# A change to a kernel

A Trainium2 kernel in Tile for eight cores. Each change is traced through the code before it is run; then its result is given, and at the end why.

## The inputs

From the reference program:

~~~python
kernel_name = 'mk_flamingo_gated_d1_seqx_r4_33381a'
~~~

The reference program's inputs, by name, type and shape, before any split over the cores:

~~~text
x: bfloat16 [8, 512, 256]
ctx_1024: bfloat16 [8, 512, 256]
g_xattn: bfloat16 [1]
g_ffn: bfloat16 [1]
L0_xattn_Wq: bfloat16 [256, 256]
L0_xattn_bq: bfloat16 [256]
L0_xattn_Wk: bfloat16 [256, 256]
L0_xattn_bk: bfloat16 [256]
L0_xattn_Wv: bfloat16 [256, 256]
L0_xattn_bv: bfloat16 [256]
L0_xattn_Wo: bfloat16 [256, 256]
L0_xattn_bo: bfloat16 [256]
L0_ffn_gate_w: bfloat16 [8, 256]
L0_ffn_gate_b: bfloat16 [8]
L0_ffn_expert_w: bfloat16 [8, 256, 256]
L0_ffn_expert_b: bfloat16 [8, 256]
~~~

## The kernel

This version passes the check below.

~~~python
import heapq
from contextlib import ExitStack
import concourse.bass as bass
import concourse.tile as tile
from concourse import mybir
from concourse.libnrt import ArmIdentity, get_dma_mask_from_physical
BF = mybir.dt.bfloat16
F32 = mybir.dt.float32
I32 = mybir.dt.int32
U32 = mybir.dt.uint32
ACTF = mybir.ActivationFunctionType
ALU = mybir.AluOpType
AX = mybir.AxisListType
ARMS = 256
GROUPS = [list(range(8))]
def input_shard_spec():
    b = ("core_a", "core_b", "hbm")
    return {"x": (b, None, None), "ctx_1024": (b, None, None)}
def kernel(tc, ins, outs):
    with ExitStack() as es:
        Kernel(tc, ins, outs, es).build()
HOP = {"P": 200, "A": 230, "V": 140, "G": 100, "D": 0}
class Op:
    def __init__(self, name, eng, ns, deps, fn, takes=0, frees=(), at=0):
        self.name, self.eng, self.ns, self.deps, self.fn = name, eng, ns, deps, fn
        self.takes, self.frees, self.at = takes, frees, at
        self.rank = 0
def list_schedule(ops, banks):
    by = {o.name: o for o in ops}
    for o in reversed(ops):
        if o.name.startswith("mo1.") and "mo0.%d" % (int(o.name[4:]) + 1) in by:
            nxt = by["mo0.%d" % (int(o.name[4:]) + 1)]
            o.rank = max(o.rank, nxt.rank + nxt.ns + 1500)
        for d in o.deps:
            p = by[d]
            p.rank = max(p.rank, o.rank + o.ns + HOP[p.eng])
    end, free_at, todo, order, now = {}, {}, list(ops), [], 0
    held = 0
    releases = []
    while todo:
        while releases and releases[0][0] <= now:
            held -= heapq.heappop(releases)[1]
        started = False
        for eng in {o.eng for o in todo}:
            if free_at.get(eng, 0) > now:
                continue
            ready = [o for o in todo if o.eng == eng and o.at <= now and held + o.takes <= banks
                     and all(d in end and end[d] + HOP[by[d].eng] - (60 if by[d].eng == eng else 0) * (eng != "P")
                             - (HOP["P"] if by[d].eng == eng == "P" else 0) <= now for d in o.deps)]
            if not ready:
                continue
            o = max(ready, key=lambda o: o.rank)
            todo.remove(o)
            order.append((now, o))
            end[o.name] = now + o.ns
            free_at[eng] = now + o.ns
            held += o.takes
            for f in o.frees:
                heapq.heappush(releases, (now + o.ns, f))
            started = True
        if not started:
            now += 10
    return order
class Kernel:
    def __init__(self, tc, ins, outs, es):
        self.tc, self.nc, self.ins, self.out = tc, tc.nc, ins, outs[0]
        self.cst = es.enter_context(tc.tile_pool(name="cst", bufs=1))
        self.wrk = es.enter_context(tc.tile_pool(name="wrk", bufs=4))
        self.psum = es.enter_context(tc.tile_pool(name="psum", bufs=BANKS, space=bass.MemoryType.PSUM))
        self.junk = es.enter_context(tc.tile_pool(name="junk", bufs=1, space=bass.MemoryType.PSUM))
        self.ops = []
        self.tmp = {}
    def const(self, name, shape, dtype=BF):
        tile_ = self.cst.tile(shape, dtype, name=name)
        setattr(self, name, tile_)
        return tile_
    def bank(self, key, shape, dtype=F32):
        self.tmp[key] = self.psum.tile(shape, dtype, name="ps")
        return self.tmp[key]
    def work(self, key, shape, dtype=BF):
        self.tmp[key] = self.wrk.tile(shape, dtype, name=key.split(".")[0])
        return self.tmp[key]
    def op(self, name, eng, ns, deps, fn, **kw):
        self.ops.append(Op(name, eng, ns, deps, fn, **kw))
    def build(self):
        tc, nc = self.tc, self.nc
        E = mybir.EngineType
        with tc.manual_schedule(engines={E.PE, E.Activation, E.DVE, E.Pool, E.SP}):
            self.loads()
            self.prepare_ops()
            for t in range(4):
                self.tile_ops(t)
            for at in (*FORCED, *range(*FILL)):
                self.op("fill.%d" % at, "P", 250, (), self.filler, at=at)
                self.ops[-1].rank = 10**6 * (at in FORCED)
            order = list_schedule(self.ops, BANKS)
            cc, es = None, ExitStack()
            with es:
                for now, o in order:
                    if o.eng == "D":
                        if cc is None:
                            cc = es.enter_context(
                                tc.collective(replica_groups=GROUPS, shared_outs=[self.recv[:]], sems=4))
                        o.fn(cc)
                    else:
                        o.fn()
    def filler(self):
        self.nc.tensor.matmul(out=self.pw[:], lhsT=self.warm[:, 0:128], rhs=self.warm[:], start=True, stop=True)
    def send(self, cc, t):
        nc, out = self.nc, self.out
        send_tile(self.tc, cc, t, self.recv, self.y)
        nc.sync.dma_start(out=out[0, 128 * t:128 * t + 128, :], in_=self.y[:, t])
        nc.sync.dma_start(out=out[1:8, 128 * t:128 * t + 128, :].rearrange("r p d -> p r d"),
                          in_=self.recv[:, t, 1:8])
    def loads(self):
        nc, ins, const = self.nc, self.ins, self.const
        V, S, P, T = nc.vector, nc.scalar, nc.gpsimd, nc.tensor
        x_sb = const("x_sb", [128, 4, 256])
        for h, eng in enumerate((nc.sync, S)):
            eng.dma_start(out=x_sb[:, 2 * h:2 * h + 2],
                          in_=ins["x"][0, 256 * h:256 * h + 256].rearrange("(t p) d -> p t d", p=128))
        cT = const("cT", [128, 2, 512])
        nc.sync.dma_start_transpose(out=cT[:], in_=ins["ctx_1024"][0])
        self.wt = {}
        for n in ("k", "q", "v", "o"):
            self.wt[n] = const("wt_" + n, [128, 2, 256])
            nc.sync.dma_start_transpose(out=self.wt[n][:], in_=ins["L0_xattn_W" + n][:, :])
        ewT = const("ewT", [128, 2, 8, 256])
        for e in range(0, 8, 2):
            nc.sync.dma_start_transpose(
                out=ewT[:, :, e:e + 2, :].rearrange("p c e o -> p c (e o)"),
                in_=ins["L0_ffn_expert_w"][e:e + 2].rearrange("e o h -> (e o) h"))
        ident = const("ident", [128, 128])
        V.memset(ident[:], 0.0)
        P.affine_select(out=ident[:], in_=ident[:], pattern=[[-1, 128]], compare_op=ALU.not_equal,
                        fill=1.0, base=0, channel_multiplier=1)
        warm = const("warm", [128, 512])
        V.memset(warm[:], 0.0)
        ones = const("ones", [1, 128])
        V.memset(ones[:], 1.0)
        gcol, bqc, bvc = const("gcol", [128, 2]), const("bqc", [128, 2]), const("bvc", [128, 2])
        rows, gw_sb, eb_sb = const("rows", [1, 264]), const("gw_sb", [8, 256]), const("eb_sb", [8, 256])
        pmi, pmb, pm = const("pmi", [128, 1], I32), const("pmb", [128, 1], I32), const("pm", [128, 2], F32)
        P.iota(pmi[:], pattern=[[0, 1]], base=0, channel_multiplier=1)
        iot = const("iot", [128, 2, 8], U32)
        P.iota(iot[:], pattern=[[0, 2], [1, 8]], base=0, channel_multiplier=0)
        with nc.allow_non_contiguous_dma("bias vectors as columns"):
            P.dma_start(out=bqc[:], in_=ins["L0_xattn_bq"][:].rearrange("(c p) -> p c", p=128))
            S.dma_start(out=bvc[:], in_=ins["L0_xattn_bv"][:].rearrange("(c p) -> p c", p=128))
            P.dma_start(out=gcol[:, 0:1], in_=ins["g_xattn"][:].partition_broadcast(128))
            P.dma_start(out=gcol[:, 1:2], in_=ins["g_ffn"][:].partition_broadcast(128))
        P.dma_start(out=rows[:, 0:256], in_=ins["L0_xattn_bo"][None, :])
        mask = const("mask", [128, 64])
        V.memset(mask[:], 1.0)
        nhalf = const("nhalf", [128, 2], F32)
        V.memset(nhalf[:], -0.5)
        V.tensor_scalar(out=pmb[:], in0=pmi[:], scalar1=4, scalar2=1, op0=ALU.logical_shift_right, op1=ALU.bitwise_and)
        V.tensor_scalar(out=pm[:, 1:2], in0=pmb[:], scalar1=0.25, scalar2=None, op0=ALU.mult)
        V.tensor_scalar(out=pm[:, 0:1], in0=pmb[:], scalar1=-0.25, scalar2=0.25, op0=ALU.mult, op1=ALU.add)
        kT = const("kT", [128, 2, 576])
        V.memset(kT[:, :, 0:64], 0.0)
        vxo, vxe = const("vxo", [128, 4, 16, 17]), const("vxe", [128, 4, 16, 17])
        V.memset(vxo[:, :, :, 16:17], 1.0)
        V.memset(vxe[0:64, 0, :, :], 0.0)
        const("recv", [128, 4, 8, 256])
        const("xT", [128, 2, 512])
        const("qx", [128, 2, 2, 512])
        const("y", [128, 4, 256])
        const("tg", [128, 2], F32)
        const("bqm", [128, 2, 2], F32)
        const("mv1", [128, 4, 2], F32)
        const("rs1", [128, 4], F32)
        const("brow", [1, 256])
        const("wto", [128, 2, 256])
        const("gwt", [128, 2, 8])
        S.activation(out=self.tg[:, 0:1], in_=nhalf[:, 0:1], func=ACTF.Exp)
        self.pw = self.junk.tile([128, 512], F32, name="pw")
        for _ in range(8):
            self.filler()
    def prepare_ops(self):
        nc, op, tmp = self.nc, self.op, self.tmp
        V, S, P, T = nc.vector, nc.scalar, nc.gpsimd, nc.tensor
        x_sb, mv, rs = self.x_sb, self.mv1, self.rs1
        for h in range(2):
            for t in (2 * h, 2 * h + 1):
                def bn(t=t):
                    st = self.work("st1.%d" % t, [128, 6], F32)
                    V.bn_stats(out=st[:], in_=x_sb[:, t])
                def ag(t=t):
                    V.bn_aggr(out=mv[:, t], in_=tmp["st1.%d" % t][:])
                op("bn1.%d" % t, "V", 335, (), bn, at=2700 + 350 * h)
                op("ag1.%d" % t, "V", 75, ("bn1.%d" % t,), ag)
            def ad(h=h):
                V.tensor_scalar(out=rs[:, 2 * h:2 * h + 2], in0=mv[:, 2 * h:2 * h + 2, 1], scalar1=1e-5, scalar2=None,
                                op0=ALU.add)
            def pw(h=h):
                P.tensor_tensor(out=rs[:, 2 * h:2 * h + 2], in0=rs[:, 2 * h:2 * h + 2], in1=self.nhalf[:], op=ALU.pow)
            op("ad1.%d" % h, "V", 70, ("ag1.%d" % (2 * h), "ag1.%d" % (2 * h + 1)), ad)
            op("pw1.%d" % h, "G", 664, ("ad1.%d" % h,), pw)
            for t in (2 * h, 2 * h + 1):
                def xn(t=t):
                    o = self.work("xn.%d" % t, [128, 256])
                    V.tensor_scalar(out=o[:], in0=x_sb[:, t], scalar1=mv[:, t, 0:1], scalar2=rs[:, t:t + 1],
                                    op0=ALU.subtract, op1=ALU.mult)
                def tr(t=t):
                    self.transposes("pxt.%d" % t, tmp["xn.%d" % t])
                def cp(t=t):
                    S.copy(out=self.xT[:, :, 128 * t:128 * t + 128], in_=tmp["pxt.%d" % t][:])
                op("xn1.%d" % t, "V", 256, ("pw1.%d" % h,), xn)
                op("tr1.%d" % t, "P", 120, ("xn1.%d" % t,), tr, takes=1)
                op("cp1.%d" % t, "A", 264, ("tr1.%d" % t,), cp, frees=(1,))
        for co in range(2):
            def km(co=co):
                pk = self.bank("pk.%d" % co, [128, 512])
                for ci in range(2):
                    T.matmul(out=pk[:], lhsT=self.wt["k"][:, ci, 128 * co:128 * co + 128], rhs=self.cT[:, ci, :],
                             start=(ci == 0), stop=(ci == 1))
            def kc(co=co):
                S.copy(out=self.kT[:, co, 64:576], in_=tmp["pk.%d" % co][:])
            op("km.%d" % co, "P", 640, (), km, takes=1, at=4700)
            op("kc.%d" % co, "A", 478, ("km.%d" % co,), kc, frees=(1,))
        def bqm():
            for r in range(2):
                V.tensor_scalar(out=self.bqm[:, r, :], in0=self.bqc[:], scalar1=self.pm[:, r:r + 1], scalar2=None,
                                op0=ALU.mult)
        op("bqm", "V", 260, (), bqm, at=4300)
        for h in range(2):
            hs = slice(256 * h, 256 * h + 256)
            for co in range(2):
                def qm(h=h, hs=hs, co=co):
                    pq = self.bank("pq.%d%d" % (h, co), [128, 256])
                    for ci in range(2):
                        T.matmul(out=pq[:], lhsT=self.wt["q"][:, ci, 128 * co:128 * co + 128], rhs=self.xT[:, ci, hs],
                                 start=(ci == 0), stop=(ci == 1))
                def qa(h=h, hs=hs, co=co):
                    pq = tmp["pq.%d%d" % (h, co)]
                    for r in range(2):
                        out, sc, bi = self.qx[:, co, r, hs], self.pm[:, r:r + 1], self.bqm[:, r, co:co + 1]
                        if co == 0:
                            S.activation(out=out, in_=pq[:], func=ACTF.Identity, scale=sc, bias=bi)
                        else:
                            V.tensor_scalar(out=out, in0=pq[:], scalar1=sc, scalar2=bi, op0=ALU.mult, op1=ALU.add)
                op("qm.%d%d" % (h, co), "P", 250, ("cp1.%d" % (2 * h), "cp1.%d" % (2 * h + 1)), qm, takes=1, at=5900)
                op("qa.%d%d" % (h, co), "A" if co == 0 else "V", 900, ("qm.%d%d" % (h, co), "bqm"), qa, frees=(1,))
        for m in range(4):
            def vm(m=m):
                pv = self.bank("pv.%d" % m, [128, 256])
                for ci in range(2):
                    T.matmul(out=pv[:], lhsT=self.cT[:, ci, 128 * m:128 * m + 128], rhs=self.wt["v"][:, ci, :],
                             start=(ci == 0), stop=(ci == 1))
            def vc(m=m):
                V.tensor_copy(out=self.vxo[:, m, :, 0:16], in_=tmp["pv.%d" % m][:].rearrange("p (h d) -> p h d", h=16))
            op("vm.%d" % m, "P", 250, (), vm, takes=1, at=6900)
            op("vc.%d" % m, "V", 335, ("vm.%d" % m,), vc, frees=(1,))
        for h in range(2):
            def shift(h=h):
                a, b = 2 * h, 2 * h + 2
                P.dma_start(out=self.vxe[64:128, a:b], in_=self.vxo[0:64, a:b])
                lo, hi = (0, 1) if h == 0 else (1, 3)
                P.dma_start(out=self.vxe[0:64, lo + 1:hi + 1], in_=self.vxo[64:128, lo:hi])
            op("vs.%d" % h, "G", 1000, ("vc.%d" % (2 * h), "vc.%d" % (2 * h + 1)), shift)
        def masks():
            mask = self.mask
            P.affine_select(out=mask[0:64, :], in_=mask[0:64, :], pattern=[[-1, 64]], compare_op=ALU.is_ge,
                            fill=0.0, base=0, channel_multiplier=1)
            P.affine_select(out=mask[64:128, :], in_=mask[64:128, :], pattern=[[1, 64]], compare_op=ALU.is_ge,
                            fill=0.0, base=0, channel_multiplier=-1)
        def late_dma():
            P.dma_start(out=self.gw_sb[:], in_=self.ins["L0_ffn_gate_w"][:, :])
            P.dma_start(out=self.rows[:, 256:264], in_=self.ins["L0_ffn_gate_b"][None, :])
            P.dma_start(out=self.eb_sb[:], in_=self.ins["L0_ffn_expert_b"][:, :])
        op("masks", "G", 370, ("pw1.1",), masks)
        op("late", "G", 1500, ("vs.1",), late_dma)
        for t in range(4):
            for r in range(0, 8, 2):
                def clear(t=t, r=r):
                    P.memset(self.recv[:, t, r:r + 2].rearrange("p r d -> p (r d)").bitcast(F32), 0.0)
                op("clear.%d%d" % (t, r), "G", 241, ("late",), clear)
        def brow_m():
            pc = self.bank("pc", [1, 256])
            for r in range(2):
                T.matmul(out=pc[:], lhsT=self.bvc[:, r:r + 1], rhs=self.wt["o"][:, r, :], start=(r == 0), stop=False)
            T.matmul(out=pc[:], lhsT=self.ones[:, 0:1], rhs=self.rows[:, 0:256], start=False, stop=True)
        def brow_c():
            V.tensor_scalar(out=self.brow[:], in0=tmp["pc"][:], scalar1=self.tg[0:1, 0:1], scalar2=None, op0=ALU.mult)
            V.tensor_scalar(out=self.wto[:], in0=self.wt["o"][:], scalar1=self.tg[:, 0:1], scalar2=None, op0=ALU.mult)
        def gw_m():
            pg = self.bank("pg", [128, 2, 8], BF)
            for c in range(2):
                T.transpose(out=pg[:, c, :], in_=self.gw_sb[:, 128 * c:128 * c + 128], identity=self.ident[0:8, 0:8])
        def gw_c():
            V.tensor_copy(out=self.gwt[:], in_=tmp["pg"][:])
        def tanh():
            S.activation(out=self.tg[:], in_=self.gcol[:], func=ACTF.Tanh)
        op("tanh", "A", 95, (), tanh, at=4800)
        op("brm", "P", 400, (), brow_m, takes=1, at=8200)
        op("brc", "V", 680, ("brm", "tanh"), brow_c, frees=(1,))
        op("gwm", "P", 100, ("late",), gw_m, takes=1, at=13500)
        op("gwc", "V", 80, ("gwm",), gw_c, frees=(1,))
    def transposes(self, key, src):
        p = self.bank(key, [128, 2, 128], BF)
        for c in range(2):
            self.nc.tensor.transpose(out=p[:, c, :], in_=src[:, 128 * c:128 * c + 128], identity=self.ident[:])
    def tile_ops(self, t):
        nc, tmp = self.nc, self.tmp
        V, S, P, T = nc.vector, nc.scalar, nc.gpsimd, nc.tensor
        k = lambda s: "%s.%d" % (s, t)
        h = t // 2
        def op(name, eng, ns, deps, fn, **kw):
            self.op(k(name), eng, ns, tuple(d[1:] if d[0] == "@" else d if "." in d else k(d) for d in deps), fn, **kw)
        for j in range(4):
            def sm(j=j):
                ps = self.bank(k("s%d" % j), [128, 2, 2, 2, 64])
                for hg in range(2):
                    for b in range(2):
                        w = 2 * t + b
                        T.matmul(out=ps[:, hg, b], lhsT=self.kT[32 * j:32 * j + 32, hg, 64 * w:64 * w + 128],
                                 rhs=self.qx[32 * j:32 * j + 32, hg, :, 64 * w:64 * w + 64], start=True, stop=True)
            def ex(j=j):
                pT = self.work(k("pT%d" % j), [128, 2, 2, 2, 64])
                S.activation(out=pT[:], in_=tmp[k("s%d" % j)][:], func=ACTF.Exp)
            def mk(j=j):
                pv = tmp[k("pT%d" % j)][:].rearrange("p g b r q -> p (g b r) q")
                eng = P if (t, j) in POOL_MASKS else V
                eng.tensor_tensor(out=pv, in0=pv, in1=self.mask[:].unsqueeze(1).broadcast_to([128, 8, 64]),
                                  op=ALU.mult)
            op("sm%d" % j, "P", 290, ("qa.%d0" % h, "qa.%d1" % h, "kc.0", "kc.1"), sm, takes=1)
            op("ex%d" % j, "A", 478, ("sm%d" % j,), ex, frees=(1,))
            if (t, j) in POOL_MASKS:
                op("mk%d" % j, "G", 1107, ("ex%d" % j, "@masks"), mk)
            else:
                op("mk%d" % j, "V", 335, ("ex%d" % j, "@masks"), mk)
        def av():
            po = self.bank(k("po"), [128, 2, 10, 17])
            for h8 in range(8):
                j, r = divmod(h8, 2)
                for b in (1, 0):
                    vx = self.vxo if b else self.vxe
                    for hg in range(2):
                        n = 3 if hg == 0 or h8 < 6 else 8 - h8
                        T.matmul(out=po[64 * hg:64 * hg + 64, b, h8:h8 + n, :].rearrange("p h d -> p (h d)"),
                                 lhsT=tmp[k("pT%d" % j)][:, hg, b, r, :],
                                 rhs=vx[:, t, 8 * hg + h8:8 * hg + h8 + n, :].rearrange("p h d -> p (h d)"),
                                 start=True, stop=True)
        def rd():
            V.reciprocal(out=self.work(k("rd"), [128, 2, 8, 1], F32)[:], in_=tmp[k("po")][:, :, 0:8, 16:17])
        def on():
            V.tensor_tensor(out=self.work(k("on"), [128, 2, 8, 16])[:], in0=tmp[k("po")][:, :, 0:8, 0:16],
                            in1=tmp[k("rd")][:].broadcast_to([128, 2, 8, 16]), op=ALU.mult)
        op("av", "P", 1000, ("mk0", "mk1", "mk2", "mk3", "vs.%d" % h), av, takes=1)
        op("rd", "V", 165, ("av",), rd)
        op("on", "V", 335, ("rd",), on, frees=(1,))
        def to():
            pot = self.bank(k("pot"), [128, 2, 2, 64], BF)
            for b in range(2):
                T.transpose(out=pot[:, b].rearrange("p r q -> p (r q)"),
                            in_=tmp[k("on")][:, b].rearrange("p a d -> p (a d)"), identity=self.ident[:])
        def oc():
            oT = self.work(k("oT"), [128, 2, 2, 64])
            S.copy(out=oT[:].rearrange("p r b q -> p b r q"), in_=tmp[k("pot")][:])
        op("to", "P", 120, ("on",), to, takes=1)
        op("oc", "A", 264, ("to",), oc, frees=(1,))
        def wo():
            pa = self.bank(k("pa"), [128, 256])
            T.matmul(out=pa[:], lhsT=self.ident[:], rhs=self.x_sb[:, t, :], start=True, stop=False)
            T.matmul(out=pa[:], lhsT=self.ones[:, :], rhs=self.brow[:], start=False, stop=False)
            for r in range(2):
                T.matmul(out=pa[:], lhsT=tmp[k("oT")][:, r].rearrange("p b q -> p (b q)"), rhs=self.wto[:, r, :],
                         start=False, stop=(r == 1))
        def bn():
            V.bn_stats(out=self.work(k("st"), [128, 6], F32)[:], in_=tmp[k("pa")][:])
        def xc():
            S.copy(out=self.work(k("x1"), [128, 256], F32)[:], in_=tmp[k("pa")][:])
        def ag():
            V.bn_aggr(out=self.work(k("mv"), [128, 2], F32)[:], in_=tmp[k("st")][:])
        def ad():
            V.tensor_scalar(out=self.work(k("rs"), [128, 1], F32)[:], in0=tmp[k("mv")][:, 1:2], scalar1=1e-5,
                            scalar2=None, op0=ALU.add)
        def pw():
            P.tensor_tensor(out=tmp[k("rs")][:], in0=tmp[k("rs")][:], in1=self.nhalf[:, 0:1], op=ALU.pow)
        def xn():
            V.tensor_scalar(out=self.work(k("xn"), [128, 256])[:], in0=tmp[k("x1")][:], scalar1=tmp[k("mv")][:, 0:1],
                            scalar2=tmp[k("rs")][:], op0=ALU.subtract, op1=ALU.mult)
        op("wo", "P", 500, ("oc", "@brc"), wo, takes=1)
        op("bn", "V", 335, ("wo",), bn)
        op("xc", "A", 264, ("bn",), xc, frees=(1,))
        op("ag", "V", 75, ("bn",), ag)
        op("ad", "V", 70, ("ag",), ad)
        op("pw", "G", 505, ("ad",), pw)
        op("xn", "V", 323, ("pw", "xc"), xn)
        def tx():
            self.transposes(k("px"), tmp[k("xn")])
        def tc_():
            S.copy(out=self.work(k("xT2"), [128, 2, 128])[:], in_=tmp[k("px")][:])
        op("tx", "P", 120, ("xn",), tx, takes=1)
        op("tc", "A", 264, ("tx",), tc_, frees=(1,))
        def lg():
            pl = self.bank(k("pl"), [128, 8])
            for c in range(2):
                T.matmul(out=pl[:], lhsT=tmp[k("xT2")][:, c, :], rhs=self.gwt[:, c, :], start=(c == 0), stop=False)
            T.matmul(out=pl[:], lhsT=self.ones[:, :], rhs=self.rows[:, 256:264], start=False, stop=True)
        def nm():
            pl = tmp[k("pl")]
            V.tensor_reduce(out=self.work(k("nm"), [128, 1], F32)[:], in_=pl[:], axis=AX.X, op=ALU.max, negate=True)
            V.max(out=self.work(k("m8"), [128, 8], F32)[:], in_=pl[:])
        def mi():
            V.max_index(out=self.work(k("i8"), [128, 8], U32)[:], in_max=tmp[k("m8")][:], in_values=tmp[k("pl")][:])
        def ex():
            self.work(k("sx"), [128, 1], F32)
            S.activation(out=self.work(k("ex"), [128, 8], F32)[:], in_=tmp[k("pl")][:], func=ACTF.Exp,
                         bias=tmp[k("nm")][:], accum_out=tmp[k("sx")][:])
        def oh():
            V.tensor_tensor(out=self.work(k("oh"), [128, 2, 8], F32)[:], in0=self.iot[:],
                            in1=tmp[k("i8")][:, 0:2].unsqueeze(2).broadcast_to([128, 2, 8]), op=ALU.is_equal)
        def mm():
            V.tensor_tensor(out=self.work(k("mk"), [128, 8], F32)[:], in0=tmp[k("oh")][:, 0], in1=tmp[k("oh")][:, 1],
                            op=ALU.add)
        def rc():
            V.reciprocal(out=tmp[k("sx")][:], in_=tmp[k("sx")][:])
        def gt():
            V.scalar_tensor_tensor(out=self.work(k("gt"), [128, 8])[:], in0=tmp[k("ex")][:], scalar=tmp[k("sx")][:],
                                   in1=tmp[k("mk")][:], op0=ALU.mult, op1=ALU.mult)
        op("lg", "P", 150, ("tc", "@gwc"), lg, takes=1)
        op("nm", "V", 150, ("lg",), nm)
        op("mi", "V", 77, ("nm",), mi)
        op("exg", "A", 250, ("mi",), ex, frees=(1,))
        op("oh", "V", 85, ("mi",), oh)
        op("mm", "V", 77, ("oh",), mm)
        op("rc", "V", 75, ("exg",), rc)
        op("gt", "V", 138, ("rc", "mm"), gt)
        for q in range(2):
            def gb(q=q):
                pgb = self.bank(k("pgb%d" % q), [128, 4, 128])
                for e in range(4):
                    T.matmul(out=pgb[:, e, :], lhsT=tmp[k("gt")][:, 4 * q + e:4 * q + e + 1].broadcast_to([128, 128]),
                             rhs=self.ident[:], start=True, stop=True)
            def gc(q=q):
                S.copy(out=self.work(k("gbc%d" % q), [128, 4, 128])[:], in_=tmp[k("pgb%d" % q)][:])
            def xs(q=q):
                V.tensor_tensor(out=self.work(k("xs%d" % q), [128, 2, 4, 128])[:],
                                in0=tmp[k("gbc%d" % q)][:].unsqueeze(1).broadcast_to([128, 2, 4, 128]),
                                in1=tmp[k("xT2")][:].unsqueeze(2).broadcast_to([128, 2, 4, 128]), op=ALU.mult)
            op("gb%d" % q, "P", 260, ("gt",), gb, takes=1)
            op("gc%d" % q, "A", 478, ("gb%d" % q,), gc, frees=(1,))
            op("xs%d" % q, "V", 602, ("gc%d" % q,), xs)
        def gm():
            pgt = self.bank(k("pgt"), [8, 128])
            T.matmul(out=pgt[:], lhsT=tmp[k("gt")][:], rhs=self.ident[:], start=True, stop=True)
        def gtc():
            S.copy(out=self.work(k("gT"), [8, 128])[:], in_=tmp[k("pgt")][:])
        op("gm", "P", 70, ("gt",), gm, takes=1)
        op("gtc", "A", 158, ("gm",), gtc, frees=(1,))
        def mo(q):
            if q == 0:
                pm = self.bank(k("pm"), [128, 256])
            pm = tmp[k("pm")]
            for e in range(4 * q, 4 * q + 4):
                for c in range(2):
                    T.matmul(out=pm[:], lhsT=tmp[k("xs%d" % q)][:, c, e % 4, :], rhs=self.ewT[:, c, e, :],
                             start=(q == 0 and e == 0 and c == 0), stop=False)
            if q == 1:
                T.matmul(out=pm[:], lhsT=tmp[k("gT")][:], rhs=self.eb_sb[:], start=False, stop=True)
        def yy():
            V.scalar_tensor_tensor(out=self.y[:, t, :], in0=tmp[k("pm")][:], scalar=self.tg[:, 1:2],
                                   in1=tmp[k("x1")][:], op0=ALU.mult, op1=ALU.add)
        op("mo0", "P", 1000, ("xs0",), lambda: mo(0), takes=1)
        op("mo1", "P", 1130, ("xs1", "mo0", "gtc"), lambda: mo(1))
        op("y", "V", 396, ("mo1",), yy, frees=(1,))
        op("send", "D", 600, ("y",), lambda cc: self.send(cc, t))
BANKS = 7
POOL_MASKS = ((1, 3), (2, 3), (3, 3))
FORCED = (9850, 10150, 10450, 11050, 12150, 12650, 13150, 13650)
FILL = (14000, 24000, 1000)
def send_tile(tc, cc, t, recv, y_sb):
    where = {(k // 128, ArmIdentity(k, n=ARMS).logical): ArmIdentity(k, n=ARMS).pa for k in range(ARMS)}
    for arm in tc.SwitchCoreId([mybir.EngineType.Pool], n=ARMS):
        me = arm.logical % 8
        if me == 0:
            cc.wait_entry_barrier(synchronizes=[recv[:, t]])
            inc = 0
            for r in range(1, 8):
                inc += engines(where[int(arm) // 128, arm.logical + r], arm.pa).bit_count()
            cc.wait_inc(cc.sems[t], inc, acquire=[recv[:, t]])
        else:
            root = where[int(arm) // 128, arm.logical - me]
            assert root.rid == arm.pa.rid
            cc.remote_dma(recv[:, t, me, :], y_sb[:, t, :], remote_sem=cc.sems[t], pid=root.pnc,
                          routing_id=root.rid, dma_engine_mask=engines(arm.pa, root))
def engines(src, dst):
    return get_dma_mask_from_physical(src.phys, dst.phys)
~~~

## The check

Each version is built for the chip and then run in the instruction-level simulator with its race detector on. The run must end, and the outputs must be finite and agree with the reference within bounds. A version can fail by a data race, a semaphore race, a deadlock, NaN or inf, wrong values, a read of memory that it has not written, or a refusal by the build. The simulator fills memory that was never written with NaN and refuses most reads of bytes that still belong to an earlier tile. Tile gives a tile its slot at its first write; tiles of one tag take their slots in the order in which the code first writes them, while other ready work may be reordered; a deadlock over slots is found when the kernel is built. The race detector takes semaphore waits and drains, with what follows from them, as order. Queue order serves between TensorE's matmuls and transposes, except in the row-tile case below; on another engine it does not order a compute instruction's write after an earlier compute instruction's read, whatever the distance. It also counts as data races, when nothing orders them, two engines on one PSUM bank and 32-partition quadrant, reads included; two matmuls from different row tiles of one tiling mode into one bank and quadrant; and two Pool instructions in which different Q7 cores both read or both write the same 16 partitions, the cores being counted from each operand's start partition. A wait on an engine's compute instruction covers its earlier compute instructions. Most reads of SBUF or PSUM bytes last written under another tensor's name are refused, padding included.

## Change 1, to the kernel above

~~~diff
--- before.py
+++ after.py
@@ -19,7 +19,7 @@
 def kernel(tc, ins, outs):
     with ExitStack() as es:
         Kernel(tc, ins, outs, es).build()
-HOP = {"P": 200, "A": 230, "V": 140, "G": 100, "D": 0}
+HOP = {"X": 0, "P": 200, "A": 230, "V": 140, "G": 100, "D": 0}
 class Op:
     def __init__(self, name, eng, ns, deps, fn, takes=0, frees=(), at=0):
         self.name, self.eng, self.ns, self.deps, self.fn = name, eng, ns, deps, fn
@@ -28,9 +28,9 @@
 def list_schedule(ops, banks):
     by = {o.name: o for o in ops}
     for o in reversed(ops):
-        if o.name.startswith("mo1.") and "mo0.%d" % (int(o.name[4:]) + 1) in by:
+        if o.name.startswith("mo3.") and "mo0.%d" % (int(o.name[4:]) + 1) in by:
             nxt = by["mo0.%d" % (int(o.name[4:]) + 1)]
-            o.rank = max(o.rank, nxt.rank + nxt.ns + 1500)
+            o.rank = max(o.rank, nxt.rank + nxt.ns)
         for d in o.deps:
             p = by[d]
             p.rank = max(p.rank, o.rank + o.ns + HOP[p.eng])
@@ -69,12 +69,22 @@
         self.psum = es.enter_context(tc.tile_pool(name="psum", bufs=BANKS, space=bass.MemoryType.PSUM))
         self.junk = es.enter_context(tc.tile_pool(name="junk", bufs=1, space=bass.MemoryType.PSUM))
         self.ops = []
+        self.slow = False
         self.tmp = {}
     def const(self, name, shape, dtype=BF):
         tile_ = self.cst.tile(shape, dtype, name=name)
         setattr(self, name, tile_)
         return tile_
     def bank(self, key, shape, dtype=F32):
+        if self.slow:
+            flat = self.pw[:] if dtype == F32 else self.pw[:].bitcast(dtype)
+            dims = " ".join("abcdef"[i] for i in range(len(shape) - 1))
+            size = 1
+            for n in shape[1:]:
+                size *= n
+            self.tmp[key] = flat[0:shape[0], 0:size].rearrange(
+                "p (%s) -> p %s" % (dims, dims), **{"abcdef"[i]: n for i, n in enumerate(shape[1:])})
+            return self.tmp[key]
         self.tmp[key] = self.psum.tile(shape, dtype, name="ps")
         return self.tmp[key]
     def work(self, key, shape, dtype=BF):
@@ -157,6 +167,14 @@
         V.tensor_scalar(out=pmb[:], in0=pmi[:], scalar1=4, scalar2=1, op0=ALU.logical_shift_right, op1=ALU.bitwise_and)
         V.tensor_scalar(out=pm[:, 1:2], in0=pmb[:], scalar1=0.25, scalar2=None, op0=ALU.mult)
         V.tensor_scalar(out=pm[:, 0:1], in0=pmb[:], scalar1=-0.25, scalar2=0.25, op0=ALU.mult, op1=ALU.add)
+        heads, hi, ph = const("heads", [128, 3, 32]), const("hi", [128, 32], F32), const("ph", [128, 2], F32)
+        P.iota(hi[:], pattern=[[1, 32]], base=0, channel_multiplier=0, allow_small_or_imprecise_dtypes=True)
+        V.tensor_scalar(out=pmb[:], in0=pmi[:], scalar1=4, scalar2=None, op0=ALU.logical_shift_right)
+        V.tensor_copy(out=ph[:, 0:1], in_=pmb[:])
+        V.tensor_scalar(out=heads[:, 0, :], in0=hi[:], scalar1=ph[:, 0:1], scalar2=64.0, op0=ALU.is_equal, op1=ALU.mult)
+        V.tensor_scalar(out=heads[:, 1, :], in0=hi[:], scalar1=ph[:, 0:1], scalar2=None, op0=ALU.is_equal)
+        V.memset(heads[:, 2, :], 1.0)
+        const("hide", [64, 2, 128], F32)
         kT = const("kT", [128, 2, 576])
         V.memset(kT[:, :, 0:64], 0.0)
         vxo, vxe = const("vxo", [128, 4, 16, 17]), const("vxe", [128, 4, 16, 17])
@@ -269,6 +287,17 @@
             P.dma_start(out=self.gw_sb[:], in_=self.ins["L0_ffn_gate_w"][:, :])
             P.dma_start(out=self.rows[:, 256:264], in_=self.ins["L0_ffn_gate_b"][None, :])
             P.dma_start(out=self.eb_sb[:], in_=self.ins["L0_ffn_expert_b"][:, :])
+        def hides():
+            hide = self.hide
+            P.memset(hide[:], 0.0)
+            P.memset(hide[:, 1, 0:64], -3e38)
+            for z in range(2):
+                if z == 0:
+                    P.affine_select(out=hide[:, z, 0:64], in_=hide[:, z, 0:64], pattern=[[1, 64]],
+                                    compare_op=ALU.is_ge, fill=-3e38, base=0, channel_multiplier=-1)
+                P.affine_select(out=hide[:, z, 64:128], in_=hide[:, z, 64:128], pattern=[[-1, 64]],
+                                compare_op=ALU.is_ge, fill=-3e38, base=0, channel_multiplier=1)
+        op("hides", "G", 700, ("late",), hides)
         op("masks", "G", 370, ("pw1.1",), masks)
         op("late", "G", 1500, ("vs.1",), late_dma)
         for t in range(4):
@@ -276,6 +305,47 @@
                 def clear(t=t, r=r):
                     P.memset(self.recv[:, t, r:r + 2].rearrange("p r d -> p (r d)").bitcast(F32), 0.0)
                 op("clear.%d%d" % (t, r), "G", 241, ("late",), clear)
+        sqk, sqq = self.const("sqk", [128, 2, 512]), self.const("sqq", [128, 2, 2, 512])
+        for g in range(2):
+            def sq_k(g=g):
+                kk = self.kT[:, g, 64:576]
+                P.tensor_tensor(out=sqk[:, g], in0=kk, in1=kk, op=ALU.mult)
+            op("sqk.%d" % g, "G", 1060, ("kc.%d" % g,), sq_k, at=12000)
+            for r in range(2):
+                def sq_q(g=g, r=r):
+                    qq = self.qx[:, g, r]
+                    P.tensor_tensor(out=sqq[:, g, r], in0=qq, in1=qq, op=ALU.mult)
+                op("sqq.%d%d" % (g, r), "G", 1060, ("qa.0%d" % g, "qa.1%d" % g), sq_q, at=12000)
+        def norm(i):
+            if i == 0:
+                self.bank("norms", [128, 512])
+            out = tmp["norms"][32 * i:32 * i + 32]
+            if i < 2:
+                for r in range(2):
+                    T.matmul(out=out, lhsT=self.heads[:, 0, :], rhs=sqq[:, i, r], start=(r == 0), stop=(r == 1))
+            else:
+                T.matmul(out=out, lhsT=self.heads[:, 1, :], rhs=sqk[:, i - 2], start=True, stop=True)
+        for i in range(4):
+            deps = ("sqq.%d0" % i, "sqq.%d1" % i) if i < 2 else ("sqk.%d" % (i - 2),)
+            deps += ("norm.%d" % (i - 1),) if i else ()
+            op("norm.%d" % i, "P", 630 if i < 2 else 370, deps, lambda i=i: norm(i), takes=int(i == 0))
+        def big():
+            m = self.const("nmax", [128, 1], F32)
+            V.tensor_reduce(out=m[:], in_=tmp["norms"][:], axis=AX.X, op=ALU.max)
+            V.tensor_scalar(out=self.const("over", [128, 1])[:], in0=m[:], scalar1=512.0, scalar2=None, op0=ALU.is_gt)
+        def cnt():
+            T.matmul(out=self.bank("cnt", [1, 1])[:], lhsT=self.over[:], rhs=self.heads[:, 2, 0:1], start=True, stop=True)
+        def cnc():
+            V.tensor_copy(out=self.const("count", [1, 1], I32)[:], in_=tmp["cnt"][:])
+        def flag(cc=None):
+            E = mybir.EngineType
+            _, (self.unsafe,) = nc.values_load_multi_w_load_instructions(
+                self.count[0:1, 0:1], engines=(E.PE, E.Activation, E.DVE, E.Pool), min_val=0, max_val=128,
+                skip_runtime_bounds_check_because="a sum of 128 flags")
+        op("big", "V", 820, ("norm.3",), big, frees=(1,))
+        op("cnt", "P", 60, ("big",), cnt, takes=1)
+        op("cnc", "V", 70, ("cnt",), cnc, frees=(1,))
+        op("flag", "X", 400, ("cnc",), flag)
         def brow_m():
             pc = self.bank("pc", [1, 256])
             for r in range(2):
@@ -302,7 +372,8 @@
         for c in range(2):
             self.nc.tensor.transpose(out=p[:, c, :], in_=src[:, 128 * c:128 * c + 128], identity=self.ident[:])
     def tile_ops(self, t):
-        nc, tmp = self.nc, self.tmp
+        tc, nc, tmp = self.tc, self.nc, self.tmp
+        tail = []
         V, S, P, T = nc.vector, nc.scalar, nc.gpsimd, nc.tensor
         k = lambda s: "%s.%d" % (s, t)
         h = t // 2
@@ -405,7 +476,7 @@
             V.max(out=self.work(k("m8"), [128, 8], F32)[:], in_=pl[:])
         def mi():
             V.max_index(out=self.work(k("i8"), [128, 8], U32)[:], in_max=tmp[k("m8")][:], in_values=tmp[k("pl")][:])
-        def ex():
+        def ex_():
             self.work(k("sx"), [128, 1], F32)
             S.activation(out=self.work(k("ex"), [128, 8], F32)[:], in_=tmp[k("pl")][:], func=ACTF.Exp,
                          bias=tmp[k("nm")][:], accum_out=tmp[k("sx")][:])
@@ -423,7 +494,7 @@
         op("lg", "P", 150, ("tc", "@gwc"), lg, takes=1)
         op("nm", "V", 150, ("lg",), nm)
         op("mi", "V", 77, ("nm",), mi)
-        op("exg", "A", 250, ("mi",), ex, frees=(1,))
+        op("exg", "A", 250, ("mi",), ex_, frees=(1,))
         op("oh", "V", 85, ("mi",), oh)
         op("mm", "V", 77, ("oh",), mm)
         op("rc", "V", 75, ("exg",), rc)
@@ -443,6 +514,7 @@
             op("gb%d" % q, "P", 260, ("gt",), gb, takes=1)
             op("gc%d" % q, "A", 478, ("gb%d" % q,), gc, frees=(1,))
             op("xs%d" % q, "V", 602, ("gc%d" % q,), xs)
+            tail.extend((gb, gc, xs))
         def gm():
             pgt = self.bank(k("pgt"), [8, 128])
             T.matmul(out=pgt[:], lhsT=tmp[k("gt")][:], rhs=self.ident[:], start=True, stop=True)
@@ -452,21 +524,74 @@
         op("gtc", "A", 158, ("gm",), gtc, frees=(1,))
         def mo(q):
             if q == 0:
-                pm = self.bank(k("pm"), [128, 256])
+                self.bank(k("pm"), [128, 256])
             pm = tmp[k("pm")]
-            for e in range(4 * q, 4 * q + 4):
+            for e in (2 * q, 2 * q + 1):
                 for c in range(2):
-                    T.matmul(out=pm[:], lhsT=tmp[k("xs%d" % q)][:, c, e % 4, :], rhs=self.ewT[:, c, e, :],
-                             start=(q == 0 and e == 0 and c == 0), stop=False)
-            if q == 1:
+                    T.matmul(out=pm[:], lhsT=tmp[k("xs%d" % (q // 2))][:, c, e % 4, :], rhs=self.ewT[:, c, e, :],
+                             start=(e == 0 and c == 0), stop=False)
+            if q == 3:
                 T.matmul(out=pm[:], lhsT=tmp[k("gT")][:], rhs=self.eb_sb[:], start=False, stop=True)
         def yy():
             V.scalar_tensor_tensor(out=self.y[:, t, :], in0=tmp[k("pm")][:], scalar=self.tg[:, 1:2],
                                    in1=tmp[k("x1")][:], op0=ALU.mult, op1=ALU.add)
-        op("mo0", "P", 1000, ("xs0",), lambda: mo(0), takes=1)
-        op("mo1", "P", 1130, ("xs1", "mo0", "gtc"), lambda: mo(1))
-        op("y", "V", 396, ("mo1",), yy, frees=(1,))
-        op("send", "D", 600, ("y",), lambda cc: self.send(cc, t))
+        for q in range(4):
+            deps = ("xs%d" % (q // 2),) + (("mo%d" % (q - 1),) if q else ()) + (("gtc",) if q == 3 else ())
+            op("mo%d" % q, "P", 525 + 131 * (q == 3), deps, lambda q=q: mo(q), takes=int(q == 0))
+        op("y", "V", 396, ("mo3",), yy, frees=(1,))
+        def send(cc):
+            self.slow = True
+            with tc.If(self.unsafe != 0):
+                self.slow_attention(t)
+                for f in (to, oc, wo, bn, xc, ag, ad, pw, xn, tx, tc_, lg, nm, mi, ex_, oh, mm, rc, gt):
+                    f()
+                for f in tail:
+                    f()
+                gm()
+                gtc()
+                for q in range(4):
+                    mo(q)
+                yy()
+            self.slow = False
+            self.send(cc, t)
+        op("send", "D", 50, ("y", "@flag"), send)
+    def slow_attention(self, t):
+        nc, tmp = self.nc, self.tmp
+        V, S, P, T = nc.vector, nc.scalar, nc.gpsimd, nc.tensor
+        on = self.work("on.%d" % t, [128, 2, 8, 16])
+        for b in range(2):
+            w = 2 * t + b
+            vx = self.vxo if b else self.vxe
+            for j in range(4):
+                ps = self.bank("slow", [64, 2, 2, 128])
+                for hg in range(2):
+                    for r in range(2):
+                        T.matmul(out=ps[:, hg, r], lhsT=self.qx[32 * j:32 * j + 32, hg, r, 64 * w:64 * w + 64],
+                                 rhs=self.kT[32 * j:32 * j + 32, hg, 64 * w:64 * w + 128], start=True, stop=True)
+                pv = ps[:].rearrange("q g r k -> q (g r) k")
+                s = self.work("slow_s", [64, 4, 128], F32)
+                st = self.work("slow_st", [64, 4], F32)
+                bc = st[:].unsqueeze(2).broadcast_to([64, 4, 128])
+                V.tensor_tensor(out=s[:], in0=pv, in1=self.hide[:, int(w == 0)].unsqueeze(1).broadcast_to([64, 4, 128]),
+                                op=ALU.add)
+                V.tensor_reduce(out=st[:], in_=s[:], axis=AX.X, op=ALU.max, negate=True)
+                V.tensor_tensor(out=s[:], in0=s[:], in1=bc, op=ALU.add)
+                S.activation(out=s[:], in_=s[:], func=ACTF.Exp)
+                V.tensor_reduce(out=st[:], in_=s[:], axis=AX.X, op=ALU.add)
+                V.reciprocal(out=st[:], in_=st[:])
+                p = self.work("slow_p", [64, 4, 128])
+                V.tensor_tensor(out=p[:], in0=s[:], in1=bc, op=ALU.mult)
+                pt = self.bank("slow", [128, 4, 64], BF)
+                for g in range(4):
+                    T.transpose(out=pt[:, g], in_=p[:, g], identity=self.ident[0:64, 0:64])
+                pts = self.work("slow_pt", [128, 4, 64])
+                S.copy(out=pts[:], in_=pt[:])
+                po = self.bank("slow", [128, 2, 16])
+                for hg in range(2):
+                    for r in range(2):
+                        T.matmul(out=po[64 * hg:64 * hg + 64, r, :], lhsT=pts[:, 2 * hg + r],
+                                 rhs=vx[:, t, 8 * hg + 2 * j + r, 0:16], start=True, stop=True)
+                V.tensor_copy(out=on[:, b, 2 * j:2 * j + 2], in_=po[:])
 BANKS = 7
 POOL_MASKS = ((1, 3), (2, 3), (3, 3))
 FORCED = (9850, 10150, 10450, 11050, 12150, 12650, 13150, 13650)
~~~

### Trace

1. Hunks in order.
- `HOP` gains engine "X". The rank rule keys on `mo3.` instead of `mo1.`.
- `bank()` gains a `slow` branch that returns views of the junk bank `pw`.
- `loads` adds `heads`, `hi`, `ph` and `hide`, and rewrites `pmb`.
- `prepare_ops` adds `hides`, the squares `sqk`/`sqq`, the four `norm` matmuls, `big`, `cnt`, `cnc` and `flag`.
- `tile_ops` renames `ex` to `ex_`, splits `mo` into four and wraps the send: `tc.If(self.unsafe != 0)` recomputes the tile.
- `slow_attention` is new, with tags `slow_s`, `slow_st`, `slow_p` and `slow_pt`.

2. `heads`. `pmi>>4` gives 0..7 over 128 partitions and is copied to fp32 `ph`. `hi` holds 0..31 in each partition. Column c of `heads[:, 0]` is 64 where p>>4 == c, so columns 8..31 are zero, not unwritten. `heads[:, 2]` is memset to 1, so all three planes have writers. The rewrite of `pmb` follows its earlier readers and Tile tracks that overwrite.

3. Squares. `sqk.g` reads `kT[:, g, 64:576]`, written by `kc.g`. `sqq.gr` reads `qx[:, g, r]`, written by `qa.0g` and `qa.1g`, which are the two halves of the 512 columns at co = g. The deps name exactly these writers. All operands are SBUF and start at partition 0, so each Pool core keeps its own 16 partitions and no PSUM operand reaches GpSimd.

4. `norm`. Trip i=0 allocates `norms` [128,512] fp32, 2048 bytes, one bank. It writes partitions 0..31 with two K=128 matmuls, start then stop. i=1 takes 32..63, i=2 takes 64..95, and i=3 takes 96..127. Does the start of i=1 erase i=0? The Trainium skill's PSUM page makes the cleared zero region the bank times the quadrants written, so quadrant 0 keeps its sums. All matmuls use the full row height, so no row-tile conflict arises. `big` reads 128 written partitions after `norm.3`.

5. Flag chain. `over` [128,1] bf16 against `heads[:, 2, 0:1]` gives [1,1] in PSUM. `cnc` converts it to int32 in SBUF. `flag` depends on `cnc`, and every send depends on `@flag`, so `self.unsafe` exists in Python before its use. `flag` runs through the non-"D" branch as `o.fn()`. The bodies of `values_load_multi_w_load_instructions` and of `tc.If` are not printed.

6. Bank budget. `norms` is taken at `norm.0` and freed by `big`; `cnt` is taken and freed by `cnc`. Could seven banks jam? In the worst case four `pm` banks plus `norms` make five, leaving two for `gb1`, `gm` and the rest, each freed by an op that needs no further bank. The squares need none. Frees come from ops already emitted, so the eighth tile finds a slot whose last reader stands earlier in code order.

7. `mo`. q=0 covers e=0,1 from `xs0`; q=1 covers e=2,3 from `xs0` with e%4 = 2,3; q=3 covers e=6,7 from `xs1` with indices 2,3. start is true once, at e=0, c=0. The `gT` matmul ends the group at q=3 and has `gtc` among its deps. The sum is the same as before.

8. `slow` banks share `pw`; is one view overwritten while live? In sequence: `pot` is read by `oc`, `pa` by `bn` and `xc`, `px` by `tc_`, `pl` by `nm`, `mi` and `ex_`, then `pgb0` by `gc`, `pgb1`, `pgt`, and `pm` by `yy`. Each is consumed before the next write, and Tile tracks the accesses on the one tile. Sizes: [64,2,2,128] fp32 is 512 elements; [128,2,128] bf16 is 256 of the 1024 bitcast elements. Both fit.

9. Row tiles in `slow_attention`. j=0 writes `pw` from rows 0..31 and j=1 from rows 32..63. Could these two meet in one bank? Between them stand the V read of `ps`, the transposes, the `po` matmuls and V's `tensor_copy` of `po`; the j=1 write must wait for that read. Closed by `V.tensor_copy(out=on[:, b, 2 * j:2 * j + 2], in_=po[:])`. Head order h8 = 2j+r matches the fast path.

10. Masks. `hide` z=0 keeps k>=q in the first 64 keys and k'<=q in the second, matching `mask`. z=1 hides the first 64, matching the zeroed `vxe`. Values near -3e38 plus a score stay finite, and exp gives 0.

11. Work slots. Tag `x1`, four bufs: the fast path may hold x1.0..x1.3 before the first send, and the slow x1.0 needs a fifth. x1.0's last reader `yy` precedes `send.0`, so a slot is free. At send 1, x1.1 is also done. The other shared tags follow the same pattern, since every fast tile of t feeds `y.t`. `tmp` entries replaced by the slow path are not read later outside it. The tags `slow_*` are used serially. Growth is about 16 KiB with `sqk`, `sqq` and `hide` extra, small against the space.

12. Nothing makes `send` depend on `hides` or on the clears. Could a send be emitted first, so that a core other than the root stores unwritten `recv`? `late` ends near 12.5 us by the estimated times. Six squares then hold Pool to about 19 us, with three Pool masks (3.3 us) and four `pw` (2 us) mixed in. `hides` (700) and sixteen clears (3.9 us) have the lowest rank; ties go to list order, so `hides` goes first, then tile 0's clears. Even run back to back, Pool is done near 29 us.

13. The sends: `flag` trails the last square by about 2.4 us. Vector needs roughly 4.8 us per tile from about 9.5 us, plus 820 for `big`, so `y.3` falls past 30 us, and `y.0` has low rank on Vector. Pool waits on other engines in between, which lets clears slip in. The margin looks adequate, though the exact list is not computed here.

14. `hides` and Pool cores: all its operands start at partition 0 on 64 partitions, so the same core touches the same bytes.

15. The `If` writes `y[:, t]` again and `self.send` reads it afterwards. Tile sees the write inside the block and orders the Sync and Pool reads after it. SP is not among the flag's engines, yet no SP instruction stands inside the block.

16. Forecast: no certain fault is found. The riskiest new access is the store of `recv` after clears pushed behind the squares, closed by step 13's margin; the unseen `If` inside the collective is the other doubt. The change is expected to pass.

Verdict before the run: it passes the check (chance of passing: 66 in 100).

### Result

The version passed the check.

## Why change 1 passed

A near version deadlocked:

~~~text
concourse.bass_interp.DeadlockException: Deadlock detected!
Tile ps_908 (needed by I-905, BassTileConditionalBlock from kernel.py::533) is waiting for a slot of tag 'ps' (without tag= or offset=, a tile's tag is its name) of pool 'psum' (bufs=7); only 2 of that tag's slots are held (by ps_843, ps_888), but this control-flow block can't start until as many are free as its body uses.
If the tiles on a line above must be live at the same time, raise bufs= for their tag or give some of them another tag.
Core 0, ins I-1206, BassTileSwitchBlock from kernel.py::589 deadlocked waiting for instruction I-1205, InstTensorScalarPtr from kernel.py::526 to complete in instruction I-1206
[cut]
~~~

From that version to this one (the hunks that bear on the fault; one other is left out):

~~~diff
--- before.py
+++ after.py
@@ -76,4 +77,13 @@
         return tile_
     def bank(self, key, shape, dtype=F32):
+        if self.slow:
+            flat = self.pw[:] if dtype == F32 else self.pw[:].bitcast(dtype)
+            dims = " ".join("abcdef"[i] for i in range(len(shape) - 1))
+            size = 1
+            for n in shape[1:]:
+                size *= n
+            self.tmp[key] = flat[0:shape[0], 0:size].rearrange(
+                "p (%s) -> p %s" % (dims, dims), **{"abcdef"[i]: n for i, n in enumerate(shape[1:])})
+            return self.tmp[key]
         self.tmp[key] = self.psum.tile(shape, dtype, name="ps")
         return self.tmp[key]
@@ -531,4 +541,5 @@
         op("y", "V", 396, ("mo3",), yy, frees=(1,))
         def send(cc):
+            self.slow = True
             with tc.If(self.unsafe != 0):
                 self.slow_attention(t)
@@ -542,6 +553,7 @@
                     mo(q)
                 yy()
+            self.slow = False
             self.send(cc, t)
-        op("send", "D", 50, ("y", "@flag"), send, takes=2, frees=(2,))
+        op("send", "D", 50, ("y", "@flag"), send)
     def slow_attention(self, t):
         nc, tmp = self.nc, self.tmp
@@ -551,5 +563,4 @@
             w = 2 * t + b
             vx = self.vxo if b else self.vxe
-            po = self.bank("slow_po", [128, 8, 16])
             for j in range(4):
                 ps = self.bank("slow", [64, 2, 2, 128])
@@ -576,9 +587,10 @@
                 pts = self.work("slow_pt", [128, 4, 64])
                 S.copy(out=pts[:], in_=pt[:])
+                po = self.bank("slow", [128, 2, 16])
                 for hg in range(2):
                     for r in range(2):
-                        T.matmul(out=po[64 * hg:64 * hg + 64, 2 * j + r, :], lhsT=pts[:, 2 * hg + r],
+                        T.matmul(out=po[64 * hg:64 * hg + 64, r, :], lhsT=pts[:, 2 * hg + r],
                                  rhs=vx[:, t, 8 * hg + 2 * j + r, 0:16], start=True, stop=True)
-            V.tensor_copy(out=on[:, b], in_=po[:])
+                V.tensor_copy(out=on[:, b, 2 * j:2 * j + 2], in_=po[:])
 BANKS = 7
 POOL_MASKS = ((1, 3), (2, 3), (3, 3))
~~~

The riskiest place is PSUM inside `with tc.If(self.unsafe != 0):`. The body redoes a whole tile, and every `self.bank(...)` there would ask pool `psum` for a slot while fast-path tiles hold some of the seven. `if self.slow:` prevents it: `bank` returns a view of `pw`, so the block asks for no `ps` slot.

The near version ran without that branch. Its message states the deciding rule: a control-flow block "can't start until as many are free as its body uses". Two slots were held, by `ps_843` and `ps_888`, so five of seven were free, and the block needed more. The scheduler had reserved only `takes=2`, so it could emit the block while fast banks were live. The holders' releases likely come later in the program; the message does not name them.

Sharing one bank is sound because each view is consumed before the next write. The near `slow_po` lived across the `j` loop and would have been overwritten in `pw`. Now `po` is made per `j` and copied out by `V.tensor_copy(out=on[:, b, 2 * j:2 * j + 2], in_=po[:])`.

Whether the check's inputs ever take the branch is not shown, so the slow path's values count as not run.

On a chip. No chip run of this version is shown, and a pass in the simulator leaves that open.

The trace in hindsight. Step 8 decided it, though only as bytes and lifetimes in `pw`; neither it nor step 6 asks how many `ps` slots the conditional block claims, the risk that deadlocked the near version.

Step 11 "about 16 KiB": `slow_s`, `slow_p`, `slow_pt` at four buffers are 8 + 4 + 2 = 14 KiB, plus a small `slow_st`. Step 13 "past 30 us": its own figures give 9.5 + 4 × 4.8 + 0.82 = 29.5 us. Its "roughly 4.8 us per tile" fits tile 0 only: tiles 1 to 3 give one mask each to Pool, and their Vector ops sum to 4.51 us, so the same sum comes to about 28.7 us. Step 1 "the four `norm` matmuls": the four `norm` ops issue six matmuls, two each for i=0 and i=1.

Steps 12, 13 and 16 rest on an uncomputed list order; step 5 on unprinted bodies. The pass settles, for the simulator, that no `recv` store met unwritten bytes and that the `If` builds inside the collective.

To carry over. When a change puts pool tiles inside a Tile `If`, compare the slots its whole body needs with those that live tiles outside leave free. If the body instead shares one bank, check that each view is read out before the next is written.
